# A change to a kernel

A Trainium2 kernel in raw Bass. Each change is traced through the code before it is run; then its result is given, and at the end why.

## The inputs

From the reference program:

~~~python
kernel_name = 'mk_prb_d1_jaxref_r8_49c55d'
_drawn_inputs = setup_inputs
def setup_inputs(seed: int=0):
    np.random.seed(seed)
    _w = jnp.asarray
    def _L0_attn_setup():
        import jax, jax.numpy as jnp
        import numpy as np
        D_MODEL = 256
        HEADS = 16
        HEAD_DIM = D_MODEL // HEADS
        key = jax.random.key(seed)
        k1, k2, k3 = jax.random.split(key, 3)
        B, S = (1, 256)
        x = jax.random.normal(k1, (B, S, D_MODEL), dtype=jnp.float32)
        Wqkv_w = jax.random.normal(k2, (D_MODEL + 2 * HEAD_DIM, D_MODEL), dtype=jnp.float32) * D_MODEL ** (-0.5)
        Wqkv_b = jnp.zeros((D_MODEL + 2 * HEAD_DIM,), dtype=jnp.float32)
        out_w = jax.random.normal(k3, (D_MODEL, D_MODEL), dtype=jnp.float32) * D_MODEL ** (-0.5)
        out_b = jnp.zeros((D_MODEL,), dtype=jnp.float32)
        return {'x': x, 'Wqkv_w': Wqkv_w, 'Wqkv_b': Wqkv_b, 'out_w': out_w, 'out_b': out_b}
    _L0_attn_in = _L0_attn_setup()
    def _L0_ffn_setup():
        import jax, jax.numpy as jnp
        import numpy as np
        D_MODEL = 256
        FFN_HIDDEN = 256
        N_EXPERTS = 16
        TOP_K = 4
        key = jax.random.key(seed)
        k1, k2, k3, k4, k5 = jax.random.split(key, 5)
        scale = 1.0 / np.sqrt(D_MODEL)
        x = jax.random.normal(k1, (2, 512, D_MODEL), dtype=jnp.float32)
        w_router = jax.random.normal(k2, (N_EXPERTS, D_MODEL), dtype=jnp.float32) * scale
        w_gate = jax.random.normal(k3, (N_EXPERTS, D_MODEL, FFN_HIDDEN), dtype=jnp.float32) * scale
        w_up = jax.random.normal(k4, (N_EXPERTS, D_MODEL, FFN_HIDDEN), dtype=jnp.float32) * scale
        w_down = jax.random.normal(k5, (N_EXPERTS, FFN_HIDDEN, D_MODEL), dtype=jnp.float32) * (1.0 / np.sqrt(FFN_HIDDEN))
        return {'x': x, 'w_router': w_router, 'w_gate': w_gate, 'w_up': w_up, 'w_down': w_down}
    _L0_ffn_in = _L0_ffn_setup()
    _d = {'L0_attn_x': _L0_attn_in['x'], 'L0_attn_Wqkv_w': _L0_attn_in['Wqkv_w'], 'L0_attn_Wqkv_b': _L0_attn_in['Wqkv_b'], 'L0_attn_out_w': _L0_attn_in['out_w'], 'L0_attn_out_b': _L0_attn_in['out_b'], 'L0_ffn_w_router': _L0_ffn_in['w_router'], 'L0_ffn_w_gate': _L0_ffn_in['w_gate'], 'L0_ffn_w_up': _L0_ffn_in['w_up'], 'L0_ffn_w_down': _L0_ffn_in['w_down']}
    _x0 = _d['L0_attn_x']
    _d['L0_attn_x'] = jax.random.normal(jax.random.fold_in(jax.random.key(seed), 1), (8, 256, 256), dtype=_x0.dtype)
    del _x0
    return _d
def setup_inputs(seed=0):
    import zlib
    import numpy as np
    out = dict(_drawn_inputs(seed))
    spreads = {'L0_attn_Wqkv_b': (0.0, 0.1), 'L0_attn_out_b': (0.0, 0.1)}
    factors = {}
    for name, (base, spread) in spreads.items():
        noise = np.random.default_rng([zlib.crc32(name.encode()), seed]).standard_normal(out[name].shape)
        drawn = base * np.exp(spread * noise) if base else spread * noise
        out[name] = jnp.asarray(drawn.astype(out[name].dtype))
    for name, factor in factors.items():
        out[name] = (out[name] * factor).astype(out[name].dtype)
    return out
~~~

## The kernel

This version passes the check below. Parts that the changes do not touch are left out, as marked.

~~~python
from contextlib import ExitStack
import concourse.bass as bass
from concourse import mybir
ALU = mybir.AluOpType
ACT = mybir.ActivationFunctionType
AX = mybir.AxisListType
F32 = mybir.dt.float32
F32R = mybir.dt.float32r
# ... lines 9 to 14 stand in the diff
MASKED = -1e30
class Steps:
    def __init__(self, eng, sem):
        self.eng, self.sem, self.n = eng, sem, 0
# ... lines 19 to 22 left out
def attention_and_experts(nc, x, wqkv, bqkv, wout, bout, wrouter, wgate, wup, wdown, out):
    B, S, D = x.shape
    E, _, F = wgate.shape
    T = B * S
    NT = T // P
    HD = (wqkv.shape[0] - D) // 2
    H = D // HD
    KC = D // P
    FC = F // P
    GT = 4
    NG = NT // GT
    GW = GT * P
# ... lines 35 to 37 left out
    NB = 12
    NHP = H // NU
    RING = 4
# ... lines 41 to 56 stand in the diff
            return ctx.enter_context(nc.sbuf_tensor(name, shape, dt))
        def sem(name):
            return ctx.enter_context(nc.semaphore(name))
        bank = ctx.enter_context(nc.psum_tensor("bank", [P, 8, 512], F32))
        with nc.sbuf_tensor("wgu_low", [P, (E - 4) * KC, 2 * F], F32) as wgu_low:
            with nc.sbuf_tensor("qs_wgu", [P, 2, H, HALF], F32R) as qs_wgu:
# ... lines 63 to 68 stand in the diff
        ks = sb("ks", [P, KBUF, KV, P], F32R)
        v_all = sb("v_all", [P, NT, VW])
        pt = sb("pt", [P, 2, NU, H * QC])
        ct = sb("ct", [P, 2, NHP, P])
        out_buf = sb("out_buf", [P, 4 * D])
        ctx_n = out_buf[:, 0:2 * D].rearrange("p (a d) -> p a d", a=2)
        cxt = out_buf[:, 2 * D:].rearrange("p (a c t) -> p a c t", a=2, c=KC)
        rden = sb("rden", [P, 2, H])
        pmax = sb("pmax", [P, 2, 2, H, NU])
        pmax1 = sb("pmax1", [P, H, NU])
# ... lines 79 to 86 left out
        wqT = sb("wqT", [P, KC, D])
        wvrkT = sb("wvrkT", [P, KC, 48])
        woT = sb("woT", [P, KC, D])
# ... lines 90 to 92 left out
        bo = sb("bo", [P, D])
        stats = sb("stats", [P, NT, 6])
        mv = sb("mv", [P, NT, 2])
        var_e = sb("var_e", [P, NT])
        std0 = sb("std0", [P, NT])
        rstd = sb("rstd", [P, NT])
        logits = sb("logits", [P, NT, E])
        probs = sb("probs", [P, NT, E])
        rowstat = sb("rowstat", [P, NT])
        top_w = sb("top_w", [P, NT, 8])
        top_e = sb("top_e", [P, NT, 8], U32)
        top_ef = sb("top_ef", [P, NT, TOP_K])
        iota_e = sb("iota_e", [P, E])
        onehot = out_buf[:].rearrange("p (t k e) -> p t k e", t=NT, k=TOP_K)
        chosen = sb("chosen", [P, NT, E], BF16)
        PADT = NT // 2
        scan_t = sb("scan_t", [P, 2, PADT + NT, E])
        PADE = E // 2
        scan_e = sb("scan_e", [P, 2, PADE + E])
        ntile_i = sb("ntile_i", [P, E], I32)
        first_row = sb("first_row", [P, E])
        slot_i = sb("slot_i", [P, NT, TOP_K], I32)
# ... lines 115 to 127 stand in the diff
        with nc.sbuf_tensor("qs_late", [P, 2, 2, H, HALF], F32R) as qs_late:
            pass
        late = sb("late", [P, WORK])
        qs = [qs_wgu[:], qs_late[:, 0], qs_late[:, 1]]
        def carve(region, spans, at=0):
            found = []
            for n in spans:
                found.append(region[:, at:at + n])
                at += n
            assert at <= WORK
            return found
        v_xn, v_xnT, v_qhl, v_khl, v_vr, v_wo = carve(
            early, [2 * GT * D, 2 * KC * GW, 2 * KC * GW, 2 * GW, GW, KC * D])
        xn = v_xn.rearrange("p (b u d) -> p b u d", b=2, u=GT)
        xnT = v_xnT.rearrange("p (b c t) -> p b c t", b=2, c=KC)
        qhl = v_qhl.bitcast(F32R).rearrange("p (a m t) -> p a m t", a=2, m=KC)
        khl = v_khl.bitcast(F32R).rearrange("p (a t) -> p a t", a=2)
        vr = v_vr
        v_wn, = carve(early, [KC * D + D], at=2 * GT * D + 2 * KC * GW)
# ... lines 147 to 157 stand in the diff
        x_in = [sem(f"x_in{g}") for g in range(NG)]
        w_in = sem("w_in")
        b_in = sem("b_in")
# ... lines 161 to 163 left out
        masks = sem("masks")
# ... lines 165 to 189 left out
        shifted = sem("shifted")
        exped = sem("exped")
        chosen_ready = sem("chosen_ready")
# ... lines 193 to 202 stand in the diff
        qs_padded = sem("qs_padded")
        p1_ps = sem("p1_ps")
        max_done = sem("max_done")
# ... lines 206 to 221 left out
        gathered = [sem(f"gathered{r}") for r in range(RING)]
        y_sent = [sem(f"y_sent{r}") for r in range(RING)]
        xgT_ps = sem("xgT_ps")
        xgT_ready = sem("xgT_ready")
        gu_ps = sem("gu_ps")
        silu_ready = sem("silu_ready")
        h_ready = sem("h_ready")
# ... lines 229 to 233 left out
        odd_zeroed = sem("odd_zeroed")
        merged = sem("merged")
        XT_BANK = [0, 6]
        CHOICE_PARTS = [(0, 1), (1, 3), (3, 4)]
# ... lines 238 to 250 left out
        def _(sp):
            def load_x(g):
                sp.dma_start(xs[:, g * GT:(g + 1) * GT, :],
                             x_rows[g * GW:(g + 1) * GW, :].rearrange("(u p) d -> p u d", p=P)
# ... lines 255 to 258 left out
            sp.dma_start(wq_nat, wqkv[0:D, :].rearrange("(m p) d -> p m d", p=P)).then_inc(w_in, 16)
            sp.dma_start(wvrk_nat[0:16, :], wqkv[D + HD:D + 2 * HD, :]).then_inc(w_in, 16)
            sp.dma_start(wvrk_nat[16:32, :], wrouter).then_inc(w_in, 16)
            sp.dma_start(wvrk_nat[32:48, :], wqkv[D:D + HD, :]).then_inc(w_in, 16)
            load_x(1)
            for m in range(KC):
                sp.dma_start(bq[:, m:m + 1], bqkv[m * P:(m + 1) * P].rearrange("(h d a) -> d h a", d=HD, a=1),
                             allow_slow_non_contiguous=True).then_inc(b_in, 16)
            sp.wait_ge(consts, 1)
            sp.dma_start(bvrk[0:16, :], column(bqkv[D + HD:D + 2 * HD])).then_inc(b_in, 16)
            sp.dma_start(bvrk[32:48, :], column(bqkv[D:D + HD])).then_inc(b_in, 16)
            sp.dma_start(wo_nat, wout.rearrange("(m p) d -> p m d", p=P)).then_inc(wo_in, 16)
            load_x(2)
            load_x(3)
            sp.dma_start(bo[:, :], bout.partition_broadcast(P)).then_inc(bo_in, 16)
            def load_k(start, stop):
                sp.wait_ge(k_stored, 32 * (stop // GW))
                for r in range(4):
                    sp.dma_start(k_all[16 * r:16 * r + 16, start:stop].bitcast(F32), k_d[r // 2, :, start:stop]
                                 ).then_inc(k_all_in, 16)
            def load_q(b, half):
                for r in range(4):
# ... lines 281 to 292 stand in the diff
                         ).then_inc(odd_zeroed, 16)
            store_xn(0)
            for g in range(NG):
                cols = slice(g * GW, (g + 1) * GW)
                sp.wait_ge(kl_ready, g + 1)
                for a in range(2):
                    sp.dma_start(k_d[a, :, cols], khl[32:48, a, :].bitcast(F32)).then_inc(k_stored, 16)
                if g < NG - 1:
                    store_xn(g + 1)
                if g == 2:
                    sp.wait_ge(q_stored, 64)
                    for half in range(2):
                        load_q(0, half)
                sp.wait_ge(ql_ready, KC * (g + 1))
                for a in range(2):
                    for m in range(KC):
                        sp.dma_start(q_d[4 * g:4 * g + 4, a, m].rearrange("b p t -> p b t"),
                                     qhl[:, a, m].rearrange("p (b t) -> p b t", b=4).bitcast(F32)).then_inc(q_stored, 16)
                if g == 1:
                    load_k(0, GW)
            def load_m(b):
                sp.wait_ge(nm_ready, b + 1)
                for a in range(2):
                    sp.dma_start(qs[b % 3][96 + a:97 + a].rearrange("o e h t -> o (e h t)").bitcast(F32),
                                 nm[:, a, :].bitcast(F32)).then_inc(m_in[b % 3], 16)
            load_k(GW, T)
            for r in range(2):
                sp.wait_ge(xn_stored[r], 16 * NG // 2)
            sp.wait_ge(vrT_ps, NG)
            for half in range(2):
                load_q(1, half)
# ... lines 324 to 329 stand in the diff
                load_m(b + 1)
                if b + 3 < B:
# ... lines 332 to 341 stand in the diff
                             xs[:, start // P:stop // P, :]).then_inc(base_stored, 16)
            sp.wait_ge(base_stored, 32)
            sp.wait_ge(merged, 16)
        @block.gpsimd
        def _(pool):
            const = Steps(pool, masks)
            pool.memset(bvrk[:, :], 0.0).then_inc(consts, 1)
            pool.wait_ge(consts, 1)
            for t in (ident, ident_b):
                const(pool.memset(t[:, :], 0.0))
            for t in (ident, ident_b):
                const(pool.affine_select(out=t[:, :], in_=t[:, :], compare_op=ALU.not_equal, fill=1.0, base=0,
                                   pattern=[[-1, P]], channel_multiplier=1))
            const(pool.memset(from_q[:], 1.0))
            const(pool.memset(after_q[:], 0.0))
            const(pool.memset(below[:], 1.0))
            const(pool.affine_select(out=from_q[:], in_=from_q[:], compare_op=ALU.is_ge, fill=0.0, base=-64,
                               pattern=[[-1, QC]], channel_multiplier=1))
            const(pool.affine_select(out=after_q[:], in_=after_q[:], compare_op=ALU.not_equal, fill=MASKED, base=63,
                               pattern=[[-QC, NU], [1, P]], channel_multiplier=-1))
            const(pool.affine_select(out=below[:], in_=below[:], compare_op=ALU.is_ge, fill=0.0, base=-1,
                               pattern=[[1, P]], channel_multiplier=-1))
            const(pool.memset(ones_b[:], 1.0))
            const(pool.memset(v_all[:, :, HD + 1:VW], 0.0))
            const(pool.memset(v_all[:, :, HD:HD + 1], 1.0))
            const(pool.memset(scan_t[:], 0.0))
# ... lines 368 to 378 stand in the diff
                const(pool.tensor_copy(ks[64:96, r, 0:NU], after_q[64:96]))
                const(pool.tensor_copy(ks[64:96, r, NU + 1:], after_q[64:96]))
                const(pool.memset(ks[64:96, r, NU].bitcast(F32), 0.0))
                const(pool.memset(ks[96:128, r].bitcast(F32), 1.0))
            def from_rows(buf):
                for half in range(2):
                    pool.tensor_copy(qs[buf][64:96, half].rearrange("p h (u q) -> p (h u) q", q=QC),
                                     from_q[64:96].unsqueeze(1).to_broadcast([32, H * NU, QC])).then_inc(qs_padded, 1)
            from_rows(0)
            pool.wait_ge(qs_padded, 2)
            def add_bias(g):
                pool.wait_ge(bo_in, 16)
                pool.wait_ge(xn_ready, GT * (g + 1))
                for t in range(GT * g, GT * (g + 1)):
                    pool.tensor_tensor(xs[:, t, :], xs[:, t, :], bo[:, :], ALU.add).then_inc(xb_ready, 1)
            for g in range(NG):
                add_bias(g)
            def copy_k(b):
                pool.wait_ge(k_all_in, 64 if b < 2 else 128)
                if b >= KBUF:
                    pool.wait_ge(s_ps, (b - KBUF + 1) * NB)
                for at, n, kt in ((0, NU + 1, 0), (NU + 1, NU, 1)):
                    keys = k_all[:, b * S + kt * P:b * S + (kt + 1) * P]
                    pool.tensor_copy(ks[0:64, b % KBUF, at:at + n], keys.unsqueeze(1).to_broadcast([64, n, P])
                                     ).then_inc(k_ready, 1)
            copy_k(0)
            copy_k(1)
# ... lines 406 to 408 left out
            pool.wait_ge(xb_ready, NT)
            from_rows(1)
            pool.wait_ge(w_ps, 3)
            pool.wait_ge(q_stored, 64 * NG)
# ... lines 413 to 439 stand in the diff
            def send(j):
                pool.wait_ge(y_ready, j + 1)
                if j == 0:
                    pool.wait_ge(base_stored, 32)
                elif j == 1:
                    pool.wait_ge(odd_zeroed, 16)
# ... lines 446 to 452 stand in the diff
            for j in range(AHEAD):
                gather(j)
            for j in range(MT):
                if j + AHEAD < MT:
# ... lines 457 to 459 left out
            for j in (MT - 2, MT - 1):
                send(j)
            for r in range(RING):
# ... lines 463 to 465 left out
            pool.dma_start(out_rows.rearrange(long_rows, a=8), odd_d.rearrange(long_rows, a=8), accum_op=ALU.add,
# ... lines 467 to 470 left out
        def _(pe):
            pe.wait_ge(masks, 4)
            pe.wait_ge(w_in, 16 * N_W)
            for c in range(KC):
                for m in range(KC):
                    last = pe.transpose(bank[:, 6, c * D + m * P:c * D + (m + 1) * P],
# ... lines 477 to 482 left out
            def transpose_x(g):
# ... lines 484 to 486 left out
                for u in range(GT):
                    pe.wait_ge(xn_ready, GT * g + u + 1)
                    for c in range(KC):
                        t = pe.transpose(bank[:, XT_BANK[g % 2] + c, u * P:(u + 1) * P], xn[:, g % 2, u, c * P:(c + 1) * P],
# ... lines 491 to 515 left out
            for c in range(KC):
                for m in range(KC):
                    last = pe.transpose(bank[:, 7, c * D + m * P:c * D + (m + 1) * P],
# ... lines 519 to 532 left out
            def queries(b, n, rows):
                half, u, kv = block_of(n)
                return ks[0:rows, b % KBUF, kv, :], qs[b % 3][0:rows, half, :, u * QC:(u + 1) * QC]
            def scores_for_max(b, n):
                N = b * NB + n
                if n == 0:
                    pe.wait_ge(k_ready, 2 * b + 2)
# ... lines 540 to 549 stand in the diff
                    pe.wait_ge(o_added, 2 * b - 3)
                pe.transpose(bank[:, 7, 0:P], pmax[:, b % 2].rearrange("p a h u -> p (a h u)"), ident[:, :]).then_inc(nm_ps, 1)
            def scores(b, n):
                N = b * NB + n
                if n == 0:
                    pe.wait_ge(m_in[b % 3], 32 * (b // 3 + 1))
                if N >= 2:
                    pe.wait_ge(exp_done, N - 1)
                k, q = queries(b, n, 98)
                pe.matmul(bank[:, 3 + N % 2, :], k, q, start=True, stop=True).then_inc(s_ps, 1)
            def weigh_v(b, g):
# ... lines 561 to 566 left out
                for j in range(4):
                    mm = pe.matmul(bank[32 * j:32 * j + 32, 5, :], v_all[:, 2 * b + kt, :], weights[:, j],
                                   start=(kt == 0), stop=(g != 1), skip_group_check=True)
                mm.then_inc(pv_ps, 1)
            def context(b, qt):
                pe.wait_ge(ct_ready, 2 * b + qt + 1)
                if (b, qt) == (0, 0):
                    pe.wait_ge(route_ready, 1)
# ... lines 575 to 587 left out
            def project_out(b, qt):
                pe.wait_ge(cxt_ready, 2 * b + qt + 1)
                for c in range(KC):
# ... lines 591 to 596 stand in the diff
                for n in [NB + n for n in LATE_START.get(s, ())] if b == 0 else [b * NB + s + AHEAD_MAX]:
                    if n < B * NB:
                        scores_for_max(n // NB, n % NB)
            def batch(b):
# ... lines 601 to 606 stand in the diff
                            transpose_context(b - 1, 0)
                        if s == 3:
                            context(b - 1, 1)
# ... lines 610 to 622 left out
            def count_choices():
                pe.wait_ge(masks, 11)
                pe.wait_ge(xT_act, 2 * NG - 1)
                pe.wait_ge(chosen_ready, len(CHOICE_PARTS))
# ... lines 627 to 633 stand in the diff
                scores_for_max(0, n)
                if n == 2:
                    count_choices()
            for n in range(NB // 2):
# ... lines 638 to 645 left out
            pe.wait_ge(tile_e_ready, 1)
            def tile_xT(j, r, came):
                pe.wait_ge(gathered[r], came)
                for c in range(KC):
                    t = pe.transpose(bank[:, 7, c * P:(c + 1) * P], xg[:, r, c * P:(c + 1) * P], ident[:, :])
                t.then_inc(xgT_ps, 1)
            def expert(j):
                return pe.value_load(tile_e[0:1, bass.ds(j, 1)], min_val=0, max_val=E - 1)
            def tile_gate_up(j, buf, e):
                pe.wait_ge(xgT_ready, j + 1)
                for c in range(KC):
                    mm = pe.matmul(bank[:, 2 + buf, :], xT[:, buf, c, :],
                                   wgu[:, bass.ds(e * KC + c, 1), :], start=(c == 0), stop=(c == KC - 1))
                mm.then_inc(gu_ps, 1)
            def tile_hT(j, buf):
                pe.wait_ge(h_ready, j + 1)
                for c in range(FC):
                    t = pe.transpose(bank[:, 6, c * P:(c + 1) * P], hh[:, buf, c * P:(c + 1) * P], ident[:, :])
                t.then_inc(hT_ps, 1)
            def tile_down(j, buf, e):
                pe.wait_ge(hT_ready, j + 1)
                for c in range(FC):
                    mm = pe.matmul(bank[:, 4 + buf, 0:D], hT[:, buf, c, :],
                                   wdn[:, bass.ds(e * FC + c, 1), :], start=(c == 0), stop=(c == FC - 1))
# ... lines 670 to 701 left out
            pe.wait_ge(y_ready, MT - 3)
            tile_down(MT - 2, MT % 2, e0)
            tile_hT(MT - 1, (MT - 1) % 2)
            pe.wait_ge(y_ready, MT - 2)
            tile_down(MT - 1, (MT - 1) % 2, e1)
        @block.scalar
        def _(act):
            def root(g):
                ts = slice(g * GT, (g + 1) * GT)
                act.wait_ge(var_ready, g + 1)
                act.activation(std0[:, ts], var_e[:, ts], ACT.Sqrt).then_inc(std_ready, 1)
# ... lines 713 to 719 left out
            def exp_logits(part):
                start, stop = CHOICE_PARTS[part]
                act.wait_ge(shifted, part + 1)
# ... lines 723 to 734 left out
            act.wait_ge(masks, 13)
            act.wait_ge(b_in, 64)
            for g in range(NG):
# ... lines 738 to 769 left out
                act.activation(logits[:, g * GT:(g + 1) * GT, :], vl[:, :, HD:HD + E], ACT.Copy
                               ).then_inc(vl_ready, 1)
            exp_logits(2)
            def exp_scores(b, n):
                N = b * NB + n
                G = N // NU
                act.wait_ge(s_ps, N + 1)
                if n % NU == 0 and G >= 2:
                    act.wait_ge(pv_ps, G - 1)
                act.activation(pt[:, G % 2, n % NU, :], bank[:, 3 + N % 2, :], ACT.Exp).then_inc(exp_done, 1)
# ... lines 780 to 784 left out
            def keep_cxt(b, qt):
                act.wait_ge(t_ps, 2 * b + qt + 1)
                act.activation(cxt[:, qt].rearrange("p c t -> p (c t)"), bank[:, out_bank(b, qt), 0:D], ACT.Copy
                               ).then_inc(cxt_ready, 1)
# ... lines 789 to 794 stand in the diff
                    else:
                        act.wait_ge(s_ps, NB * (B - 1))
                dst = wdn[:, rows, :] if which == 2 else wgu[:, rows, which * F:(which + 1) * F]
                act.dma_start(dst, src).then_inc(experts_in, 16)
            def batch(b):
                for s in range(NB):
# ... lines 801 to 815 left out
                        keep_context(b, 0)
            for b in range(B):
                batch(b)
# ... lines 819 to 825 stand in the diff
                               ).then_inc(xgT_ready, 1)
            def tile_y(j, r, sent):
# ... lines 828 to 830 left out
                act.activation(ys[:, r, :], bank[:, 4 + r % 2, 0:D], ACT.Copy).then_inc(y_ready, 1)
            def tiles(base, turn, first, n=RING):
                for u in range(n):
                    j = base + u
# ... lines 835 to 846 left out
            tiles(RING, 1, False)
            with act.Fori(2, TURNS) as i:
                tiles(i * RING, i, False)
            tiles(TURNS * RING, TURNS, False, REST)
            for j in (MT - 2, MT - 1):
                tile_y(j, j % RING, 16 * (j // RING))
        @block.vector
        def _(dve):
            ln = Steps(dve, dve_ln)
            def normalise(g):
                ts = slice(g * GT, (g + 1) * GT)
                for t in range(ts.start, ts.stop):
# ... lines 859 to 861 left out
                for t in range(ts.start, ts.stop):
                    last = dve.bn_aggr(mv[:, t, :], stats[:, t, :])
                ln(last)
                dve.tensor_scalar(var_e[:, ts], mv[:, ts, 1], LN_EPS, None, ALU.add).then_inc(var_ready, 1)
# ... lines 866 to 868 left out
                ln(dve.tensor_tensor(rstd[:, ts], rstd[:, ts], std0[:, ts], ALU.add))
                ln(dve.tensor_scalar(rstd[:, ts], rstd[:, ts], 0.5, None, ALU.mult))
                ln(dve.reciprocal(rstd[:, ts], rstd[:, ts]))
# ... lines 872 to 874 left out
                for u in range(GT):
                    t = g * GT + u
                    dve.tensor_scalar(xn[:, g % 2, u, :], xs[:, t, :], mv[:, t, 0:1], rstd[:, t:t + 1],
                                      ALU.subtract, ALU.mult).then_inc(xn_ready, 1)
# ... lines 879 to 882 left out
            dve.tensor_scalar(bq_s[:, :], bq[:, :], QSCALE, None, ALU.mult).then_inc(w_dve, 1)
# ... lines 884 to 887 left out
            rt = Steps(dve, dve_rt)
            choice = onehot.rearrange("p t k e -> p (t k) e")
            def choose(part):
                start, stop = CHOICE_PARTS[part]
                ts = slice(start * GT, stop * GT)
                def spread(ap, n):
                    return ap.unsqueeze(2).to_broadcast([P, (stop - start) * GT, n])
                dve.wait_ge(vl_ready, stop)
                rt(dve.tensor_reduce(rowstat[:, ts], logits[:, ts], AX.X, ALU.max))
                dve.tensor_tensor(logits[:, ts], logits[:, ts], spread(rowstat[:, ts], E), ALU.subtract
                                  ).then_inc(shifted, 1)
                dve.wait_ge(exped, part + 1)
                rt(dve.tensor_reduce(rowstat[:, ts], probs[:, ts], AX.X, ALU.add))
                rt(dve.reciprocal(rowstat[:, ts], rowstat[:, ts]))
                rt(dve.tensor_tensor(probs[:, ts], probs[:, ts], spread(rowstat[:, ts], E), ALU.mult))
                for t in range(ts.start, ts.stop):
                    last = dve.max(top_w[:, t, :], probs[:, t, :])
                rt(last)
                for t in range(ts.start, ts.stop):
                    last = dve.max_index(top_e[:, t, :], top_w[:, t, :], probs[:, t, :])
                rt(last)
# ... lines 909 to 916 stand in the diff
                                     top_ef[:, ts].rearrange("p t k -> p (t k)").unsqueeze(2).to_broadcast([P, n, E]),
                                     iota_e[:].unsqueeze(1).to_broadcast([P, n, E]), ALU.is_equal))
# ... lines 919 to 924 stand in the diff
                                         in1=khl[32:48, 0, :].bitcast(F32), op0=ALU.add, op1=ALU.subtract
                                         ).then_inc(kl_ready, 1)
                if g == 1:
# ... lines 928 to 932 left out
                for m in range(KC):
                    dve.wait_ge(qh_ready, KC * g + m + 1)
                    dve.scalar_tensor_tensor(out=qhl[:, 1, m, :], in0=bank[:, 3 + m, :],
                                             scalar=bq_s[:, m:m + 1], in1=qhl[:, 0, m, :].bitcast(F32),
                                             op0=ALU.add, op1=ALU.subtract).then_inc(ql_ready, 1)
# ... lines 938 to 940 left out
            scanned_t = scan_t[:, (NT.bit_length() - 1) % 2]
            scanned_e = scan_e[:, (E.bit_length() - 1) % 2]
            count = scanned_t[:, PADT + NT - 1, :]
            before = scanned_t[:, PADT - 1:PADT + NT - 1, :]
            end = scanned_e[:, PADE:]
            def sum_over_tiles():
                dve.wait_ge(place_ps, 1)
                dve.wait_ge(odd_zeroed, 16)
                rt(dve.tensor_copy(probs[:].rearrange("p t e -> p (t e)"), bank[:, 6, 0:NT * E]))
                rt(dve.tensor_copy(scan_t[:, 0, PADT:, :], bank[:, 6, NT * E:2 * NT * E].rearrange("p (t e) -> p t e", t=NT)))
                src, step = 0, 1
                while step < NT:
                    rt(dve.tensor_tensor(scan_t[:, 1 - src, PADT:, :], scan_t[:, src, PADT:, :],
                                         scan_t[:, src, PADT - step:PADT + NT - step, :], ALU.add))
                    src, step = 1 - src, 2 * step
            def first_rows():
                rt(dve.tensor_scalar(ntile_i[:, :], count, float(P - 1), None, ALU.add))
                rt(dve.tensor_scalar(ntile_i[:, :], ntile_i[:, :], P.bit_length() - 1, None,
                                     ALU.logical_shift_right))
                rt(dve.tensor_copy(scan_e[:, 0, PADE:], ntile_i[:, :]))
                esrc, step = 0, 1
                while step < E:
                    rt(dve.tensor_tensor(scan_e[:, 1 - esrc, PADE:], scan_e[:, esrc, PADE:],
                                         scan_e[:, esrc, PADE - step:PADE + E - step], ALU.add))
                    esrc, step = 1 - esrc, 2 * step
                rt(dve.tensor_tensor(first_row[:, :], end, ntile_i[:, :], ALU.subtract))
                rt(dve.tensor_scalar(first_row[:, :], first_row[:, :], float(P), None, ALU.mult))
            def choice_slots():
                rt(dve.tensor_tensor(probs[:], probs[:], before, ALU.add))
                rt(dve.tensor_tensor(probs[:], probs[:], first_row[:].unsqueeze(1).to_broadcast([P, NT, E]),
                                     ALU.add))
                for k in range(TOP_K):
                    last = dve.tensor_tensor(onehot[:, :, k, :], onehot[:, :, k, :], probs[:], ALU.mult)
                rt(last)
                rt(dve.tensor_reduce(slot_f[:].rearrange("p t k -> p (t k)"), choice, AX.X, ALU.add))
            def slot_numbers():
                rt(dve.tensor_copy(slot_i[:], slot_f[:]))
# ... lines 978 to 987 stand in the diff
                rt(dve.tensor_reduce(tile_ef[:], tile_ge, AX.X, ALU.add))
                dve.tensor_scalar(tile_e[:], tile_ef[:], float(E - 1), None, ALU.min).then_inc(tile_e_ready, 1)
            mx = Steps(dve, dve_mx)
            def row_max(b, n):
                N = b * NB + n
# ... lines 993 to 999 stand in the diff
                dve.tensor_tensor(pmax[:, b % 2, 1], pmax[:, b % 2, 1], pmax1[:], ALU.max).then_inc(max_joined, 1)
            def split_max(b):
# ... lines 1002 to 1004 left out
                mx(dve.tensor_reduce(nm_f[:, :], bank[:, 7, 0:P].rearrange("p (g q) -> p q g", q=QC), AX.X, ALU.max,
# ... lines 1006 to 1008 left out
            def normalise_context(b, qt):
                dve.wait_ge(c_ps, b * 2 + (qt + 1))
                c = bank[:, ctx_bank(b, qt), :].rearrange("p (h v) -> p h v", h=H)
                dve.reciprocal(rden[:, qt, :], c[:, :, HD]).then_inc(rden_ready, 1)
                dve.wait_ge(rden_ready, b * 2 + (qt + 1))
                dve.tensor_tensor(ctx_n[:, qt].rearrange("p (h v) -> p h v", h=H), c[:, :, 0:HD],
                                  rden[:, qt, :].unsqueeze(2).to_broadcast([P, H, HD]), ALU.mult
                                  ).then_inc(ctx_ready, 1)
            def add_out(b, qt):
                dve.wait_ge(o_ps, b * 2 + (qt + 1))
                tile = xs[:, 2 * b + qt, :]
                dve.tensor_tensor(tile, tile, bank[:, out_bank(b, qt), D:2 * D], ALU.add).then_inc(o_added, 1)
            def batch(b):
                for s in range(NB):
                    n = b * NB + s + NB + NB // 2
                    if n < B * NB:
# ... lines 1025 to 1033 stand in the diff
                            add_out(b - 1, 0)
                        if s == 5:
                            normalise_context(b - 1, 1)
# ... lines 1037 to 1042 left out
            for n in range(NB):
# ... lines 1044 to 1047 left out
            for n in range(1, NB // 2):
# ... lines 1049 to 1053 left out
            dve.wait_ge(xb_ready, NT)
            for b in range(B):
                if b == B - 1:
# ... lines 1057 to 1066 stand in the diff
                dve.wait_ge(hT_ps, j + 1)
# ... lines 1068 to 1074 stand in the diff
                        if u == 2:
                            add_out(B - 1, 1)
                    if not (first and u == 0):
                        tile_hT(base + u - 1, (u + 1) % 2)
            tiles(0, True)
            with dve.Fori(1, TURNS) as i:
                tiles(i * RING, False)
            tiles(TURNS * RING, False, REST)
            tile_hT(MT - 1, (MT - 1) % 2)
# ... lines 1084 to 1086 left out
def kernel(**inputs):
# ... lines 1088 to 1093 left out
    for name in _INS:
        a = _np.ascontiguousarray(inputs[name])
        arrays[f"in_{name}_dram"] = a
        args.append(nc.dram_tensor(f"in_{name}_dram", a.shape, _mybir.dt.from_np(a.dtype), kind="ExternalInput").ap())
    for i, (shape, dtype) in enumerate(_OUTS):
        dt = _mybir.dt.from_np(_np.dtype(dtype))
        args.append(nc.dram_tensor(f"out_{i}_dram", shape, dt, kind="ExternalOutput").ap())
# ... lines 1101 to 1103 left out
~~~

## The check

Each version is built for the chip and then run in the instruction-level simulator with its race detector on. The run must end, and the outputs must be finite and agree with the reference within bounds. A version can fail by a data race, a semaphore race, a deadlock, NaN or inf, wrong values, a read of memory that it has not written, or a refusal by the build. The simulator fills memory that was never written with NaN and refuses most reads of bytes that still belong to an earlier tile.

## Change 1, to the kernel above

~~~diff
--- before.py
+++ after.py
@@ -9,6 +9,7 @@
 BF16 = mybir.dt.bfloat16
 I32 = mybir.dt.int32
 U32 = mybir.dt.uint32
+F16 = mybir.dt.float16
 P = 128
 TOP_K = 4
 LN_EPS = 1e-5
@@ -41,16 +42,17 @@
     KBUF = 3
     MT = (T * TOP_K + E * (P - 1)) // P
     TURNS, REST = MT // RING, MT % RING
-    NOROW = T
+    NL = NT * TOP_K
+    HOTS = 32
+    MTE = MT + MT % 2
     assert (D, S, F, HD, E, KC, FC) == (2 * P, 2 * P, 2 * P, 16, 16, 2, 2) and T & (T - 1) == 0
     VW = 32
     QSCALE = float(HD) ** -0.5
     x_rows = x.rearrange("b s d -> (b s) d")
     out_rows = out.rearrange("b s d -> (b s) d")
-    xn_d = nc.dram_tensor("xn_d", (T, D), F32).ap()
+    xn_d = nc.dram_tensor("xn_d", (T, D + E), F32).ap()
     q_d = nc.dram_tensor("q_d", (2 * B, 2, KC, P, HALF), F32).ap()
     k_d = nc.dram_tensor("k_d", (2, HD, T), F32).ap()
-    slots_d = nc.dram_tensor("slots_d", (P * MT, 2), I32).ap()
     odd_d = nc.dram_tensor("odd_d", (T, D), F32).ap()
     with ExitStack() as ctx:
         def sb(name, shape, dt=F32):
@@ -63,6 +65,9 @@
                 pass
         wgu = sb("wgu", [P, E * KC, 2 * F])
         wdn = sb("wdn", [P, E * FC, D])
+        hot = wgu[:, (E // 2) * KC:(E // 2 + 4) * KC, :].rearrange("p r f -> p (r f)").bitcast(F16)
+        hot_p = hot[:, 0:HOTS * P].rearrange("p (r c) -> p r c", r=HOTS)
+        hot_j = hot[:, HOTS * P:HOTS * (P + MTE)].rearrange("p (r c) -> p r c", r=HOTS)
         xs = sb("xs", [P, NT, D])
         k_all = wdn[0:64, (E - 4) * FC:, :].rearrange("p r f -> p (r f)").bitcast(F32R)
         KV = 2 * NU + 1
@@ -115,13 +120,15 @@
         slot_p = sb("slot_p", [P, NT, TOP_K], I32)
         slot_f = sb("slot_f", [P, NT, TOP_K])
         slot_pf = sb("slot_pf", [P, NT, TOP_K])
-        row_coef = sb("row_coef", [P, NT, TOP_K, 2], I32)
+        slot_jf = sb("slot_jf", [P, NT, TOP_K])
+        iota_p = sb("iota_p", [P, P])
+        row_no = sb("row_no", [P, NT])
         tile_no = sb("tile_no", [1, MT])
         tile_ge = scan_t[0:1].rearrange("p a t e -> p (a t e)").bitcast(BF16)[:, 0:MT * E].rearrange("p (j e) -> p j e", j=MT)
         tile_ef = sb("tile_ef", [1, MT])
         tile_e = sb("tile_e", [1, MT], I32)
-        slots = sb("slots", [P, MT + RING, 2], I32)
-        get_row = sb("get_row", [P, MT + RING], I32)
+        slots = sb("slots", [P, MT], I32)
+        get_row = sb("get_row", [P, MT], I32)
         WORK = 32 * 256
         with nc.sbuf_tensor("early", [P, WORK], F32) as early:
             pass
@@ -147,11 +154,9 @@
         wq_nat = v_wn[:, 0:KC * D].rearrange("p (m d) -> p m d", m=KC)
         wvrk_nat = v_wn[:, KC * D:KC * D + D]
         wo_nat = v_wo.rearrange("p (m d) -> p m d", m=KC)
-        v_xg, v_xT, v_s, v_h, v_hT, v_y = carve(late, [RING * D, 2 * D, 2 * F, 2 * F, 2 * F, RING * D], at=WORK // 2)
-        assert (2 * RING * D + 2 * D + 6 * F) * 2 <= WORK
+        v_xg, v_xT, v_h, v_hT, v_y = carve(late, [RING * (D + E), 2 * D, 2 * F, 2 * F, RING * D], at=WORK // 2)
         xg = v_xg.rearrange("p (r d) -> p r d", r=RING)
         xT = v_xT.rearrange("p (b c t) -> p b c t", b=2, c=KC)
-        sg = v_s.rearrange("p (b f) -> p b f", b=2)
         hh = v_h.rearrange("p (b f) -> p b f", b=2)
         hT = v_hT.rearrange("p (b c t) -> p b c t", b=2, c=FC)
         ys = v_y.rearrange("p (r d) -> p r d", r=RING)
@@ -193,10 +198,11 @@
         place_ps = sem("place_ps")
         route_ready = sem("route_ready")
         tile_e_ready = sem("tile_e_ready")
-        list_init = sem("list_init")
-        init_stored = sem("init_stored")
-        scattered = [sem(f"scattered{b}") for b in range(2)]
-        list_in = sem("list_in")
+        coef_ready = sem("coef_ready")
+        coef_stored = sem("coef_stored")
+        hot_p_ready = sem("hot_p_ready")
+        hot_j_ready = sem("hot_j_ready")
+        list_ps = sem("list_ps")
         rows_ready = sem("rows_ready")
         q_in = [[sem(f"q_in{b}{h}") for h in range(2)] for b in range(3)]
         k_ready = sem("k_ready")
@@ -281,12 +287,9 @@
                     sp.dma_start(qs[b % 3][16 * r:16 * r + 16, half].rearrange("p (m h) t -> p m (h t)", m=KC).bitcast(F32),
                                  q_d[2 * b + half, r % 2].rearrange("m (d h) t -> d m (h t)", d=HD)
                                  ).then_inc(q_in[b % 3][half], 16)
-            sp.wait_ge(list_init, 1)
-            sp.dma_start(slots_d.rearrange("(p j) a -> p (j a)", p=P),
-                         slots[:, 0:MT, :].rearrange("p j a -> p (j a)")).then_inc(init_stored, 16)
             def store_xn(g):
                 sp.wait_ge(xn_ready, GT * (g + 1))
-                sp.dma_start(xn_d[g * GW:(g + 1) * GW, :].rearrange("(u p) d -> p u d", p=P), xn[:, g % 2]
+                sp.dma_start(xn_d[g * GW:(g + 1) * GW, 0:D].rearrange("(u p) d -> p u d", p=P), xn[:, g % 2]
                              ).then_inc(xn_stored[g % 2], 16)
             zeros = scan_t[:, 0].rearrange("p t e -> p (t e)")[:, 0:D]
             sp.dma_start(odd_d.rearrange("(u p) d -> p u d", p=P), zeros.unsqueeze(1).to_broadcast([P, NT, D])
@@ -324,6 +327,8 @@
             sp.wait_ge(q_stored, 64 * NG)
             sp.wait_ge(w_ps, 3)
             load_m(0)
+            sp.wait_ge(coef_ready, len(CHOICE_PARTS))
+            sp.dma_start(xn_d[:, D:D + E].rearrange("(t p) e -> p t e", p=P), logits[:]).then_inc(coef_stored, 16)
             for half in range(2):
                 load_q(2, half)
             for b in range(B - 1):
@@ -332,10 +337,6 @@
                     sp.wait_ge(s_ps, (b + 1) * NB)
                     for half in range(2):
                         load_q(b + 3, half)
-            for b in range(2):
-                sp.wait_ge(scattered[b], 16 * TOP_K * NT // 2)
-            sp.dma_start(slots[:, 0:MT, :].rearrange("p j a -> p (j a)"),
-                         slots_d.rearrange("(p j) a -> p (j a)", p=P)).then_inc(list_in, 16)
             for start, stop in ((0, (B - 1) * S), ((B - 1) * S, T)):
                 sp.wait_ge(o_added, 2 * (stop // S))
                 sp.dma_start(out_rows[start:stop, :].rearrange("(u p) d -> p u d", p=P),
@@ -368,11 +369,10 @@
             const(pool.memset(scan_e[:], 0.0))
             const(pool.iota(iota_e[:], [[1, E]], base=0, channel_multiplier=0,
                       allow_small_or_imprecise_dtypes=True))
-            const(pool.iota(row_coef[:, :, :, 0], [[P, NT], [0, TOP_K]], base=0, channel_multiplier=1))
+            const(pool.iota(row_no[:], [[P, NT]], base=1, channel_multiplier=1, allow_small_or_imprecise_dtypes=True))
+            const(pool.iota(iota_p[:], [[1, P]], base=0, channel_multiplier=0, allow_small_or_imprecise_dtypes=True))
             const(pool.iota(tile_no[:], [[1, MT]], base=0, channel_multiplier=0,
                       allow_small_or_imprecise_dtypes=True))
-            pool.iota(slots[:], [[0, MT + RING], [-NOROW, 2]], base=NOROW, channel_multiplier=0
-                      ).then_inc(list_init, 1)
             const(pool.affine_select(out=after_q[:], in_=after_q[:], compare_op=ALU.is_ge, fill=MASKED, base=95 * P * P + QC,
                                pattern=[[QC, NU], [-1, P]], channel_multiplier=-P * P))
             for r in range(KBUF):
@@ -413,27 +413,28 @@
             pool.wait_ge(k_stored, 32 * NG)
             from_rows(2)
             copy_k(2)
-            pool.wait_ge(init_stored, 16)
-            last_slot = pool.to_reg(P * MT - 1)
             pool.wait_ge(qs_padded, 6)
             pool.wait_ge(k_ready, 6)
             pool.wait_ge(route_ready, 1)
-            for t in range(NT):
+            for n in range(NL):
+                t, c = divmod(n, TOP_K)
                 b = 2 + t // 3
-                if t % 3 == 0 and KBUF <= b < B:
+                if n % (3 * TOP_K) == 0 and KBUF <= b < B:
                     copy_k(b)
                     pool.wait_ge(k_ready, 2 * b + 2)
-                for k in range(TOP_K):
-                    pool.indirect_dma_start(
-                        slots_d, bass.IndirectOffsetOnAxis(ap=slot_i[:, t, k:k + 1], axis=0),
-                        row_coef[:, t, k, :], None, bounds_check=last_slot, oob_is_err=False,
-                    ).then_inc(scattered[t % 2], 16)
+                if n >= HOTS:
+                    pool.wait_ge(list_ps, n - HOTS + 1)
+                pool.tensor_scalar(hot_p[:, n % HOTS], iota_p[:], slot_pf[:, t, c:c + 1], None, ALU.is_equal
+                                   ).then_inc(hot_p_ready, 1)
+                pool.tensor_scalar(hot_j[:, n % HOTS], iota_p[:, 0:MTE], slot_jf[:, t, c:c + 1], row_no[:, t:t + 1],
+                                   ALU.is_equal, ALU.mult).then_inc(hot_j_ready, 1)
+            pool.wait_ge(coef_stored, 16)
             pool.wait_ge(rows_ready, 1)
             last_row = pool.to_reg(T - 1)
             pool.wait_ge(s_ps, NB * (B - 1))
             def gather(j):
                 if j >= RING:
-                    pool.wait_ge(xgT_ps, j - RING + 1)
+                    pool.wait_ge(h_ready, j - RING + 1)
                 pool.indirect_dma_start(
                     xg[:, j % RING, :], None, xn_d, bass.IndirectOffsetOnAxis(ap=get_row[:, j:j + 1], axis=0),
                     bounds_check=last_row, oob_is_err=False).then_inc(gathered[j % RING], 16)
@@ -446,7 +447,7 @@
                 else:
                     pool.wait_ge(y_sent[(j - 2) % RING], 16 * ((j - 2) // RING + 1))
                 pool.indirect_dma_start(
-                    odd_d if j % 2 else out_rows, bass.IndirectOffsetOnAxis(ap=slots[:, j, 0:1], axis=0), ys[:, j % RING, :], None,
+                    odd_d if j % 2 else out_rows, bass.IndirectOffsetOnAxis(ap=slots[:, j:j + 1], axis=0), ys[:, j % RING, :], None,
                     bounds_check=last_row, oob_is_err=False, compute_op=ALU.add).then_inc(y_sent[j % RING], 16)
             AHEAD = RING - 1
             assert REST == AHEAD
@@ -540,10 +541,10 @@
                 if n % NU == 0 and n < 2 * NU:
                     pe.wait_ge(q_in[b % 3][n // NU], 64 * (b // 3 + 1))
                     pe.wait_ge(qs_padded, 2 * (b % 3) + n // NU + 1)
-                if N >= 3:
-                    pe.wait_ge(max_done, N - 2)
+                if N >= 2:
+                    pe.wait_ge(max_done, N - 1)
                 k, q = queries(b, n, 96)
-                pe.matmul(bank[:, N % 3, :], k, q, start=True, stop=True).then_inc(p1_ps, 1)
+                pe.matmul(bank[:, N % 2, :], k, q, start=True, stop=True).then_inc(p1_ps, 1)
             def transpose_max(b):
                 pe.wait_ge(max_joined, b + 1)
                 if b >= 2:
@@ -591,6 +592,11 @@
                     mm = pe.matmul(bank[:, out_bank(b, qt), D:2 * D], cxt[:, qt, c, :], woT[:, c, :], start=(c == 0),
                                    stop=(c == KC - 1))
                 mm.then_inc(o_ps, 1)
+            def list_rows(n):
+                pe.wait_ge(hot_p_ready, n + 1)
+                pe.wait_ge(hot_j_ready, n + 1)
+                pe.matmul(bank[:, 2, 0:MTE], hot_p[:, n % HOTS], hot_j[:, n % HOTS], start=(n == 0), stop=(n == NL - 1),
+                          skip_group_check=True).then_inc(list_ps, 1)
             AHEAD_MAX = NB + NB // 2
             LATE_START = {0: (6,), 1: (7,), 2: (8,), 6: (9,), 7: (10,), 8: (11,), 9: (12, 13), 10: (14, 15), 11: (16, 17)}
             def ahead(b, s):
@@ -601,6 +607,9 @@
                 for s in range(NB):
                     ahead(b, s)
                     scores(b, s)
+                    for n in range(2 * ((b - 1) * NB + s), 2 * ((b - 1) * NB + s) + 2):
+                        if 0 <= n < NL:
+                            list_rows(n)
                     if b:
                         if s == 1:
                             weigh_v(b - 1, 2)
@@ -627,7 +636,7 @@
                 flat = chosen[:].rearrange("p t e -> p (t e)")
                 pe.matmul(bank[:, 6, 0:NT * E], below[:, :], flat, start=True, stop=True)
                 pe.matmul(bank[:, 6, NT * E:2 * NT * E], ones_b[:, :], flat, start=True, stop=True).then_inc(place_ps, 1)
-            pe.wait_ge(masks, 19 + 4 * KBUF)
+            pe.wait_ge(masks, 20 + 4 * KBUF)
             pe.wait_ge(vl_ready, NG)
             pe.wait_ge(ql_ready, KC * NG)
             for n in range(NB):
@@ -789,6 +798,8 @@
             def load_experts(b, which):
                 src = (wgate, wup, wdown)[which][bass.ds(b * (E // B), E // B)].rearrange("e (c p) f -> p (e c) f", p=P)
                 rows = bass.ds(b * (E // B * KC), E // B * KC)
+                if b == E // 2 // (E // B) and which == 0:
+                    act.wait_ge(list_ps, NL)
                 if b >= B - 2:
                     if which == 2:
                         act.wait_ge(k_ready, 2 * B)
@@ -819,7 +830,7 @@
             keep_cxt(B - 1, 0)
             def tile_silu(j, buf):
                 act.wait_ge(gu_ps, j + 1)
-                act.activation(sg[:, buf, :], bank[:, 2 + buf, 0:F], ACT.Silu).then_inc(silu_ready, 1)
+                act.activation(hh[:, buf, :], bank[:, 2 + buf, 0:F], ACT.Silu).then_inc(silu_ready, 1)
             def tile_xT(j, buf):
                 act.wait_ge(xgT_ps, j + 1)
                 act.activation(xT[:, buf].rearrange("p c t -> p (c t)"), bank[:, 7, 0:D], ACT.Copy
@@ -909,8 +920,7 @@
                 dve.wait_ge(masks, 18)
                 rt(dve.tensor_reduce(rowstat[:, ts], top_w[:, ts, 0:TOP_K], AX.X, ALU.add))
                 rt(dve.reciprocal(rowstat[:, ts], rowstat[:, ts]))
-                rt(dve.tensor_tensor(row_coef[:, ts, :, 1].bitcast(F32), top_w[:, ts, 0:TOP_K],
-                                     spread(rowstat[:, ts], TOP_K), ALU.mult))
+                rt(dve.tensor_tensor(logits[:, ts], probs[:, ts], spread(rowstat[:, ts], E), ALU.mult))
                 rt(dve.tensor_copy(top_ef[:, ts], top_e[:, ts, 0:TOP_K]))
                 n = (stop - start) * GT * TOP_K
                 rt(dve.tensor_tensor(choice[:, start * GT * TOP_K:stop * GT * TOP_K],
@@ -919,6 +929,8 @@
                 with nc.allow_low_precision(reason="each sum is 0 or 1"):
                     dve.tensor_reduce(chosen[:, ts], onehot[:, ts].rearrange("p t k e -> p t e k"), AX.X, ALU.add
                                       ).then_inc(chosen_ready, 1)
+                dve.wait_ge(chosen_ready, part + 1)
+                dve.tensor_tensor(logits[:, ts], logits[:, ts], chosen[:, ts], ALU.mult).then_inc(coef_ready, 1)
             for g in range(NG):
                 dve.wait_ge(kh_ready, g + 1)
                 dve.scalar_tensor_tensor(out=khl[32:48, 1, :], in0=bank[32:48, 2, :], scalar=bvrk[32:48, :],
@@ -978,10 +990,7 @@
                 rt(dve.tensor_scalar(slot_p[:], slot_i[:], P - 1, None, ALU.bitwise_and))
                 rt(dve.tensor_scalar(slot_i[:], slot_i[:], P.bit_length() - 1, None, ALU.logical_shift_right))
                 rt(dve.tensor_copy(slot_pf[:], slot_p[:]))
-                rt(dve.tensor_copy(slot_f[:], slot_i[:]))
-                rt(dve.scalar_tensor_tensor(out=slot_f[:], in0=slot_pf[:], scalar=float(MT), in1=slot_f[:],
-                                            op0=ALU.mult, op1=ALU.add))
-                dve.tensor_copy(slot_i[:], slot_f[:]).then_inc(route_ready, 1)
+                dve.tensor_copy(slot_jf[:], slot_i[:]).then_inc(route_ready, 1)
             def tile_experts():
                 rt(dve.tensor_tensor(tile_ge, tile_no[:].unsqueeze(2).to_broadcast([1, MT, E]),
                                      end[0:1].unsqueeze(1).to_broadcast([1, MT, E]), ALU.is_ge))
@@ -993,7 +1002,7 @@
                 half, u, kv = block_of(n)
                 dve.wait_ge(p1_ps, N + 1)
                 found = pmax1[:, :, u] if kv > NU else pmax[:, b % 2, half, :, u]
-                dve.tensor_reduce(found, bank[:, N % 3, :].rearrange("p (h q) -> p h q", h=H), AX.X, ALU.max,
+                dve.tensor_reduce(found, bank[:, N % 2, :].rearrange("p (h q) -> p h q", h=H), AX.X, ALU.max,
                                   apply_transpose=True).then_inc(max_done, 1)
             def join_max(b):
                 dve.wait_ge(max_done, NB * (b + 1))
@@ -1025,9 +1034,11 @@
                         row_max(n // NB, n % NB)
                     if s == 5 and b < B - 1:
                         join_max(b + 1)
-                    if b == B - 1 and s == 6:
-                        dve.wait_ge(list_in, 16)
-                        dve.tensor_scalar(get_row[:, :], slots[:, :, 0], T - 1, None, ALU.bitwise_and
+                    if b == 4 and s == 2:
+                        dve.wait_ge(list_ps, NL)
+                        rt(dve.tensor_scalar(slots[:, :], bank[:, 2, 0:MT], -1.0, None, ALU.add))
+                        rt(dve.tensor_scalar(slots[:, :], slots[:, :], 2 * T - 1, None, ALU.bitwise_and))
+                        dve.tensor_scalar(get_row[:, :], slots[:, :], T - 1, None, ALU.bitwise_and
                                           ).then_inc(rows_ready, 1)
                     if b:
                         if s == 4:
@@ -1057,10 +1068,13 @@
                     tile_experts()
                 batch(b)
             add_out(B - 1, 0)
-            def tile_h(j, buf):
+            dve.wait_ge(tile_e_ready, 1)
+            def tile_h(j, r):
+                buf = r % 2
+                e = dve.value_load(tile_e[0:1, bass.ds(j, 1)], min_val=0, max_val=E - 1)
                 dve.wait_ge(silu_ready, j + 1)
-                dve.scalar_tensor_tensor(out=hh[:, buf, :], in0=sg[:, buf, :],
-                                         scalar=slots[:, bass.ds(j, 1), 1].bitcast(F32),
+                dve.scalar_tensor_tensor(out=hh[:, buf, :], in0=hh[:, buf, :],
+                                         scalar=xg[:, r, bass.ds(e + D, 1)],
                                          in1=bank[:, 2 + buf, F:2 * F], op0=ALU.mult, op1=ALU.mult
                                          ).then_inc(h_ready, 1)
             def tile_hT(j, buf):
@@ -1068,7 +1082,7 @@
                 dve.tensor_copy(hT[:, buf].rearrange("p c t -> p (c t)"), bank[:, 6, 0:F]).then_inc(hT_ready, 1)
             def tiles(base, first, n=RING):
                 for u in range(n):
-                    tile_h(base + u, u % 2)
+                    tile_h(base + u, u)
                     if first:
                         if u == 0:
                             normalise_context(B - 1, 1)
~~~

### Trace

1. The hunks, in order.
   - F16 is added. NL, HOTS, MTE are new, and xn_d rows grow to D+E. slots_d is removed.
   - hot, hot_p and hot_j are views in wgu. slot_jf, iota_p and row_no are new, row_coef is gone, and slots/get_row become [P, MT].
   - The late carve drops sg and widens xg.
   - New semaphores: coef_ready, coef_stored, hot_p_ready, hot_j_ready, list_ps.
   - SP: the list init and reload go, and the logits store to xn_d is added.
   - Pool: iotas change, the scatter becomes one-hot builds, and gather waits on h_ready.
   - PE: p1 uses banks N % 2, list_rows accumulates in bank 2, masks is 20 + 4*KBUF.
   - ACT: a list_ps wait in load_experts; Silu writes hh.
   - DVE: coefficients in logits, slot_jf, slots decoded from bank 2, tile_h with value_load.

2. Constants. T = 2048, NT = 16, TOP_K = 4, so NL = 64. MT = (8192 + 2032) // 128 = 79, so MTE = 80. TURNS = 19 and REST = 3. The pmax transpose has 2*16*NU = 128 columns, hence NU = 4. NB = 12, KBUF = 3, B = 8.

3. Do the hot views fit? Rows 16 to 24 of wgu hold 8*512 fp32 = 8192 fp16, and 32*(128 + 80) = 6656 are used. wgu_low spans 24 rows, so qs_wgu starts at row 24 and does not overlap. Carve end: 4096 + 1088 + 512 + 512 + 512 + 1024 = 7744, under WORK = 8192.

4. Are the values exact? row_no is 1 + 128t + p, at most 2048, an integer that fp16 holds. Each slot has one row, so the PSUM sum is row + 1, or 0 for an empty slot. Minus 1 and masked with 4095, an empty slot gives 4095, beyond last_row = 2047, and the scatter skips it. get_row gives 2047, a valid row. The arithmetic holds.

5. Masks count: 4 for the identities, 3 memsets to 7, 3 selects to 10, ones_b 11, v_all 13, the scans 15, iota_e 16, row_no 17, iota_p 18, tile_no 19, after_q 20, then four per buffer. `pe.wait_ge(masks, 20 + 4 * KBUF)` matches, and DVE's 18 covers iota_e.

6. Could bank 2 be shared wrongly? Score maxima now use banks 0 and 1, with `max_done >= N - 1`, so matmul N waits for the reduction of N-2. The start flag at n = 0 clears bank 2 only. The Trainium skill's PSUM page says a `first_mm` clears bits of the one bank over the written quadrants, so groups in other banks do not disturb the open sum. DVE reads after `list_ps >= NL`. The gate/up reuse of bank 2 needs gathers, which need rows_ready. The bodies of ctx_bank and out_bank are left out; nothing is concluded from them.

7. Who writes the coefficients? DVE writes logits after exped, multiplies by chosen after `chosen_ready >= part + 1`, and SP waits for coef_ready 3 before storing. Pool waits for coef_stored 16 before gathering. xg columns 256 to 271 therefore hold them, and `h_ready >= j - RING + 1` covers the reader tile_h before overwriting.

8. Ring of one-hots. Pool's build n >= 32 waits for list_ps n-31, the completion of matmul n-32. PE's list_rows(n) waits for both hot semaphores at n + 1. Memory reuse is ordered in both directions, leaving the question of progress.

9. Can PE and Pool block each other? Pool's loop also carries copy_k: `if n % (3 * TOP_K) == 0 and KBUF <= b < B`, where b = 2 + t // 3. copy_k waits for `s_ps >= (b - KBUF + 1) * NB`. PE's batch issues scores(b, s), then list_rows for n = 2*((b-1)*12 + s) and the next n.
   - n = 0: PE at batch 1, s = 0. Pool has no copy there, since b = 2. It needs route_ready, which DVE produces before its batches.
   - n = 12: t = 3, copy_k(3) needs s_ps 12. PE asks at batch 1, s = 6, with 19 scores issued. This passes.
   - n = 24: t = 6, copy_k(4) needs s_ps 24. PE asks at batch 2, s = 0, with 25 issued. This passes, by one.

10. Next trip, n = 36. t = 9, b = 5, and copy_k(5) waits for s_ps >= (5 - 3 + 1)*12 = 36. It comes before the tensor_scalar that builds one-hot 36. On PE, 2*((b-1)*12 + s) = 36 gives (b-1)*12 + s = 18, so batch 2, s = 6. The last score issued is N = 30, so s_ps can be at most 31. list_rows(36) waits for hot_p_ready >= 37.

11. Could s_ps be raised elsewhere? exp_scores waits `s_ps >= N + 1` for global N and scores is the printed producer with one increment each, so the count is one per block. The remaining scores 31 to 35 stand behind list_rows(36) in the PE stream. Pool has completed one-hots 0 to 35 only, and its next build stands behind copy_k(5). PE waits for Pool's 37th build while Pool waits for PE's 36th score.

12. Could Pool run ahead and pass n = 36 earlier? Its s_ps wait counts absolute scores, which PE can issue only past list_rows(36). The depth of 32 slots gives no help. The rates differ: the list advances 24 per batch of scores while the key copies allow 12 builds per batch. At n = 48 the same gap would be larger: s_ps 48 needed, 37 issued.

13. Remaining places. The ACT wait for list_ps 64 before rows 16 to 24 are loaded guards hot; the call site is left out. DVE's wait at batch 4, s = 2 lies after the PE's intended last list matmul at batch 3, s = 7, so it would be harmless if the list advanced. tile_h in place on hh reads and writes the same elements after silu_ready. tile_xT transposes only the first 256 columns of xg.

14. The forecast is a hang. The list arithmetic and ordering hold, yet the cycle at n = 36 between hot_p_ready and s_ps holds on every schedule and comes before the list is complete or any expert tile runs. No earlier race was found in the printed lines.

Verdict before the run: it deadlocks (chance of passing: 4 in 100).

### Result

The version failed with a data race.

~~~text
RaceCondition: Single-core race (core 0)
READ(scan_t) without proper synchronization with prior op WRITE(scan_t) which is Pool instruction #20, but this READ is only synchronized with Pool instructions through #5. The current op is SDMA packets on HWDGE queue of SP (qSPDynamicHW) engines 0,1,2,3,4,5,6,7,8,9,10,11,12,13,14,15 (#14 on engine 0).
Prior Instruction I-261 :  PL Memset wait:S[masks]>=13 out=[dt.float32@scan_t_set:[[768, 128], [1, 768]]] mode=Const constant=0  update:S[masks]++1
Current Instruction I-67 :  SP DMACopy out=[dt.float32@odd_d_set:[[256, 128], [32768, 16], [1, 256]]] in=[dt.float32@scan_t_set:[[768, 128], [0, 16], [1, 256]]] queue=qSPDynamicHW mode=Copy oob_is_err=True cce_op=AluOpType.bypass single_packet=False ant_dge_precooked=True  update:S[odd_zeroed]+=16
~~~

## Trying a fix

The message has SP's DMA into `odd_d` (I-67) reading `scan_t` without being ordered after Pool's memset (I-261). That memset waits for masks 13 and makes it 14. The deleted `sp.wait_ge(list_init, 1)` stood before this DMA; Pool raised `list_init` after the memset. SP's remaining earlier wait there, `consts`, covers only the `bvrk` memset. A wait for masks 14 restores the order; later increments are chained behind the fourteenth. `scan_t` is the only mask product SP reads there.

Steps 10 to 12 also stand: list matmul 36 precedes score 31, while build 36 waits behind `copy_k(5)` for `s_ps` 36. Copies must follow the matmuls' 24 per batch: `copy_k(b)` before build 24(b - 3), copies 6 and 7 after the last build.

~~~diff
--- before.py
+++ after.py
@@ -293,4 +293,5 @@
                              ).then_inc(xn_stored[g % 2], 16)
             zeros = scan_t[:, 0].rearrange("p t e -> p (t e)")[:, 0:D]
+            sp.wait_ge(masks, 14)
             sp.dma_start(odd_d.rearrange("(u p) d -> p u d", p=P), zeros.unsqueeze(1).to_broadcast([P, NT, D])
                          ).then_inc(odd_zeroed, 16)
@@ -419,6 +420,6 @@
             for n in range(NL):
                 t, c = divmod(n, TOP_K)
-                b = 2 + t // 3
-                if n % (3 * TOP_K) == 0 and KBUF <= b < B:
+                b = KBUF + n // (2 * NB)
+                if n % (2 * NB) == 0:
                     copy_k(b)
                     pool.wait_ge(k_ready, 2 * b + 2)
@@ -429,4 +430,7 @@
                 pool.tensor_scalar(hot_j[:, n % HOTS], iota_p[:, 0:MTE], slot_jf[:, t, c:c + 1], row_no[:, t:t + 1],
                                    ALU.is_equal, ALU.mult).then_inc(hot_j_ready, 1)
+            for b in range(KBUF + (NL + 2 * NB - 1) // (2 * NB), B):
+                copy_k(b)
+                pool.wait_ge(k_ready, 2 * b + 2)
             pool.wait_ge(coef_stored, 16)
             pool.wait_ge(rows_ready, 1)
~~~

Pool reaches masks 14 without needing the zero store, so the new wait ends. Copies 3, 4 and 5 before builds 0, 24 and 48 need 12, 24 and 36 scores; PE has issued 13, 25 and 37 when it asks for those builds. Copies 6 and 7 need 48 and 60 scores, and PE first needs them at step 6 of batches 4 and 5. The risk left is the unprinted ACT call sites and tile order, where `hh` is now written twice. Chance of passing: 72 in 100.

The patched version passed the check.

The run passes, so neither the reported race nor the forecast hang is met in the check; it was not run on a chip, and no hunk was run alone. Waiting for masks 14 orders the read of `scan_t` after its memset. "before build 24(b - 3)" is one choice, not a must: `copy_k(5)` also fits from build 46 on. With `copy_k(3)` ahead of build 0, no build overlaps the first 12 scores any more. The DVE wait for masks 18 stops short of `tile_no` at 19. That is no race here: `dve.wait_ge(xb_ready, NT)` stands before `tile_experts()`, and Pool raises `xb_ready` only after the chained steps that write `tile_no`.

## Why change 1 failed

The rule comes from the message and the Trainium skill's overview page: engines synchronise only through semaphores, so the zero-fill needs a wait that covers the memset of its source. Before the change `list_init` gave it, because its increment came after the chained `const` steps that include that memset.

The second rule is about progress: a Pool copy that waits for scores may stand before a one-hot build only if PE issues those scores ahead of the list matmul that needs the build. The depth of the ring does not help there, since the copy blocks Pool whatever slots are free.

A chip could be harmed by the race: the DMA may copy unwritten bytes into `odd_d`, which is accumulated into the output. How often is not run.

The trace in hindsight. Step 1 recorded "The list init and reload go" for SP, and no later step listed what the deleted wait had protected. For the kept lines below it, `zeros = scan_t[:, 0]...` and the DMA to `odd_d`, the trace never asked who writes `scan_t` first. Looking for SP waits between `sp.wait_ge(consts, 1)` and this DMA finds only the deleted one; step 5 had even counted the scans as done at 15. Step 14's "No earlier race was found" therefore rested on a search that skipped this place.

The cycle of steps 10 to 12 recounts correctly, but no run shows it: the race was reported first, and the patched version mends both at once. Step 14 named the hang as the outcome, while the race at the zero-fill comes earlier.

To carry over. When a change deletes a buffer and its initial store, take each wait deleted with it and check every later access on that queue, here a DMA reading `scan_t`, and every access on another queue that is ordered through it, for the order it drew from that wait. Where another wait does not already give that order, put one back.
